# A change to a kernel

A Trainium2 kernel in Tile for eight cores. Each change is traced through the code before it is run; then its result is given, and at the end why.

## The inputs

From the reference program:

~~~python
kernel_name = 'mk_adaln_d1_jaxref_r8_88c12a'
_drawn_inputs = setup_float32
def setup_float32(seed: int=0):
    np.random.seed(seed)
    _w = jnp.asarray
    def _L0_attn_setup():
        import math
        import jax, jax.numpy as jnp
        import numpy as np
        B, T, D = (2, 256, 256)
        NH, NKV = (32, 8)
        HD = D // NH
        key = jax.random.key(0)
        kx, kq, kk, kv, ko = jax.random.split(key, 5)
        s = 1.0 / math.sqrt(D)
        return {'x': jax.random.normal(kx, (B, T, D), dtype=jnp.float32), 'wq': jax.random.normal(kq, (D, NH * HD), dtype=jnp.float32) * s, 'wk': jax.random.normal(kk, (D, NKV * HD), dtype=jnp.float32) * s, 'wv': jax.random.normal(kv, (D, NKV * HD), dtype=jnp.float32) * s, 'wo': jax.random.normal(ko, (NH * HD, D), dtype=jnp.float32) * s}
    _L0_attn_in = _L0_attn_setup()
    def _L0_ffn_setup():
        import jax, jax.numpy as jnp
        import numpy as np
        TOP_K = 4
        key = jax.random.key(0)
        ks = jax.random.split(key, 8)
        B, S, D, E, H, HS = (2, 256, 256, 16, 128, 512)
        scaled = lambda k, shape, fan: jax.random.normal(k, shape, jnp.float32) * fan ** (-0.5)
        return {'x': jax.random.normal(ks[0], (B, S, D), jnp.float32), 'w_router': scaled(ks[1], (D, E), D), 'we1': scaled(ks[2], (E, D, H), D), 'we3': scaled(ks[3], (E, D, H), D), 'we2': scaled(ks[4], (E, H, D), H), 'ws1': scaled(ks[5], (D, HS), D), 'ws3': scaled(ks[6], (D, HS), D), 'ws2': scaled(ks[7], (HS, D), HS)}
    _L0_ffn_in = _L0_ffn_setup()
    _L0_c = _w((lambda *s: np.random.randn(*s).astype(np.float32) * 0.05)(2, 256))
    _L0_wmod = _w((lambda *s: np.random.randn(*s).astype(np.float32) * 0.05)(256, 6 * 256) * 256 ** (-0.5))
    _d = {'L0_attn_x': _L0_attn_in['x'], 'L0_attn_wq': _L0_attn_in['wq'], 'L0_attn_wk': _L0_attn_in['wk'], 'L0_attn_wv': _L0_attn_in['wv'], 'L0_attn_wo': _L0_attn_in['wo'], 'L0_ffn_w_router': _L0_ffn_in['w_router'], 'L0_ffn_we1': _L0_ffn_in['we1'], 'L0_ffn_we3': _L0_ffn_in['we3'], 'L0_ffn_we2': _L0_ffn_in['we2'], 'L0_ffn_ws1': _L0_ffn_in['ws1'], 'L0_ffn_ws3': _L0_ffn_in['ws3'], 'L0_ffn_ws2': _L0_ffn_in['ws2'], 'L0_c': _L0_c, 'L0_wmod': _L0_wmod}
    _x0 = _d['L0_attn_x']
    _d['L0_attn_x'] = jax.random.normal(jax.random.fold_in(jax.random.key(0), 1), (2, 1024, 256), dtype=_x0.dtype)
    del _x0
    return _d
def setup_float32(seed=0):
    import zlib
    import numpy as np
    out = dict(_drawn_inputs(seed))
    spreads = {}
    factors = {}
    for name, (base, spread) in spreads.items():
        noise = np.random.default_rng([zlib.crc32(name.encode()), seed]).standard_normal(out[name].shape)
        drawn = base * np.exp(spread * noise) if base else spread * noise
        out[name] = jnp.asarray(drawn.astype(out[name].dtype))
    for name, factor in factors.items():
        out[name] = (out[name] * factor).astype(out[name].dtype)
    return out
def setup_inputs():
    return {k: jnp.asarray(v).astype(jnp.bfloat16) for k, v in setup_float32(0).items()}
~~~

## The kernel

This version passes the check below.

~~~python
import concourse.bass as bass
from concourse import mybir
from concourse.libnrt import (
    PhysicalAddress,
    get_dma_mask_from_physical,
    logical_to_physical_core_id,
)
BF = mybir.dt.bfloat16
F32 = mybir.dt.float32
ACT = mybir.ActivationFunctionType
ALU = mybir.AluOpType
AX = mybir.AxisListType
ENG = mybir.EngineType
ALL8 = ("core_a", "core_b", "hbm")
QUAD = ("core_b", "hbm")
EPS = 1e-5
def input_shard_spec():
    return {
        "L0_attn_x": ("core_a", None, None),
        "L0_c": ("core_a", None),
        "L0_attn_wq": (None, QUAD),
        "L0_attn_wk": (None, QUAD),
        "L0_attn_wv": (None, QUAD),
    }
def core_plan(arm):
    me = arm.logical
    base = me - me % 8
    phys = [
        logical_to_physical_core_id(base + r, arm.node_id_4, trn_type="TRN2")
        for r in range(8)
    ]
    masks = [get_dma_mask_from_physical(phys[me % 8], p) for p in phys]
    return me % 8, phys, masks
def pick(mask, n, taken=0):
    free = [e for e in range(16) if (mask & ~taken) >> e & 1]
    assert len(free) >= n
    return sum(1 << e for e in free[:n])
CHUNKS = [[(0, 1), (2, 3)], [(4, 5)], [(6, 7)]]
def kernel(tc, ins, outs):
    nc = tc.nc
    x_d = ins["L0_attn_x"]
    out_d = outs[0]
    V, S, G, T, SY = nc.vector, nc.scalar, nc.gpsimd, nc.tensor, nc.sync
    n_of = [sum(32 * len(g) for g in c) for c in CHUNKS]
    where = {}
    for ci, c in enumerate(CHUNKS):
        off = 0
        for g in c:
            for qi in g:
                where[qi] = (ci, g, off)
            off += 32 * len(g)
    pid = SY.partition_id()
    rq = pid % 4
    with (
        tc.sbuf_pool(name="const", bufs=1) as cp,
        tc.sbuf_pool(name="work", bufs=2) as wp,
        tc.psum_pool(name="ps_s", bufs=2) as ps_s,
        tc.psum_pool(name="ps_o", bufs=1) as ps_o,
        tc.psum_pool(name="ps_m", bufs=3) as ps_m,
    ):
        yall = [cp.tile([n, 4, 64], BF, name=f"yall{i}") for i, n in enumerate(n_of)]
        gath = [cp.tile([n, 8, 256], BF, name=f"gath{i}") for i, n in enumerate(n_of)]
        def mt(shape, dt, name):
            return ps_m.tile(shape, dt, name=name, tag="m")
        xsb = cp.tile([128, 8, 256], BF, name="xsb")
        xt = x_d[0].rearrange("(t p) d -> p t d", p=128)
        ccol = cp.tile([128, 2], BF, name="ccol")
        wqr = cp.tile([128, 2, 64], BF, name="wqr")
        wkr = cp.tile([128, 2, 16], BF, name="wkr")
        wv = cp.tile([128, 2, 16], BF, name="wv")
        wmod = cp.tile([128, 2, 1536], BF, name="wmod")
        wmv = ins["L0_wmod"].rearrange("(p k) c -> p k c", k=2)
        SY.dma_start(out=xsb[:, 0:1, :], in_=xt[:, 0:1, :])
        S.dma_start(out=ccol[:], in_=ins["L0_c"].rearrange("o (p k) -> (o p) k", k=2))
        SY.dma_start(out=wmod[:, :, 0:512], in_=wmv[:, :, 0:512])
        S.dma_start(out=wqr[:], in_=ins["L0_attn_wq"].rearrange("(p k) c -> p k c", k=2))
        SY.dma_start(out=xsb[:, 1:4, :], in_=xt[:, 1:4, :])
        S.dma_start(out=wkr[:], in_=ins["L0_attn_wk"].rearrange("(p k) c -> p k c", k=2))
        S.dma_start(out=wv[:], in_=ins["L0_attn_wv"].rearrange("(p k) c -> p k c", k=2))
        SY.dma_start(out=xsb[:, 4:8, :], in_=xt[:, 4:8, :])
        wo = cp.tile([128, 2, 256], BF, name="wo")
        wr = cp.tile([128, 2, 2, 16], BF, name="wr")
        w1 = cp.tile([128, 16, 2, 128], BF, name="w1")
        w3 = cp.tile([128, 16, 2, 128], BF, name="w3")
        w2 = cp.tile([128, 16, 256], BF, name="w2")
        s1 = cp.tile([128, 2, 512], BF, name="s1")
        s3 = cp.tile([128, 2, 512], BF, name="s3")
        s2 = cp.tile([128, 4, 256], BF, name="s2")
        SY.dma_start(out=wmod[:, :, 512:1536], in_=wmv[:, :, 512:1536])
        SY.dma_start(out=wo[:], in_=ins["L0_attn_wo"].rearrange("(p k) c -> p k c", k=2))
        for h in range(2):
            SY.dma_start(out=wr[:, :, h, :], in_=ins["L0_ffn_w_router"].rearrange("(p k) c -> p k c", k=2))
        SY.dma_start(out=s1[:], in_=ins["L0_ffn_ws1"].rearrange("(p k) c -> p k c", k=2))
        SY.dma_start(out=s3[:], in_=ins["L0_ffn_ws3"].rearrange("(p k) c -> p k c", k=2))
        xres = []
        for ci, c in enumerate(CHUNKS):
            t = cp.tile([n_of[ci], 256], BF, name=f"xres{ci}")
            off = 0
            for g in c:
                L = 32 * len(g)
                xv = x_d[0, 128 * g[0] : 128 * g[0] + 4 * L, :].rearrange("(r i) d -> r i d", r=4)
                SY.dma_start(out=t[off : off + L, :], in_=xv[bass.ds(rq, 1), :, :].rearrange("o i d -> (o i) d"))
                off += L
            xres.append(t)
        SY.dma_start(out=w1[:], in_=ins["L0_ffn_we1"].rearrange("e (p k) h -> p e k h", k=2))
        SY.dma_start(out=w3[:], in_=ins["L0_ffn_we3"].rearrange("e (p k) h -> p e k h", k=2))
        SY.dma_start(out=s2[:], in_=ins["L0_ffn_ws2"].rearrange("(e p) d -> p e d", p=128))
        SY.dma_start(out=w2[:], in_=ins["L0_ffn_we2"].rearrange("e p d -> p e d"))
        identf = cp.tile([128, 128], F32, name="identf")
        ident = cp.tile([128, 128], BF, name="ident")
        causal = cp.tile([128, 128], BF, name="causal")
        mhalf = cp.tile([128, 2], F32, name="mhalf")
        V.memset(mhalf[:], -0.5)
        wqp = cp.tile([128, 2, 4, 128], BF, name="wqp")
        wkp = cp.tile([128, 2, 128], BF, name="wkp")
        V.memset(wqp[:], 0.0)
        V.memset(wkp[:], 0.0)
        vaug = cp.tile([128, 8, 2, 32], BF, name="vaug")
        V.memset(vaug[:], 0.0)
        V.memset(vaug[:, :, :, 8:9], 1.0)
        G.memset(identf[:], 1.0)
        G.affine_select(out=identf[:], in_=identf[:], pattern=[[-1, 128]], compare_op=ALU.is_equal, fill=0.0, base=0, channel_multiplier=1)
        V.tensor_copy(ident[:], identf[:])
        onecol = cp.tile([128, 1], F32, name="onecol")
        iv = identf[:].rearrange("p (c z) -> p z c", z=32)
        V.reduce_sum(onecol[:], iv[:, 8, :], axis=AX.X)
        fold = cp.tile([128, 2, 9], BF, name="fold")
        iw = ident[:].rearrange("p (t g z) -> p t g z", g=2, z=32)
        for t in range(2):
            for kk in range(2):
                V.tensor_scalar_mul(
                    wqp[:, kk, :, 64 * t : 64 * t + 64].rearrange("p j (g z) -> p j g z", z=32)[:, :, :, 0:8],
                    wqr[:, kk, :].rearrange("p (g j d) -> p j g d", g=2, j=4), 1.0)
                G.tensor_scalar_mul(
                    wqp[:, kk, :, 64 * t : 64 * t + 64].rearrange("p j (g z) -> p j g z", z=32)[:, :, :, 16:24],
                    wqr[:, kk, :].rearrange("p (g j d) -> p j g d", g=2, j=4), -1.0)
            kv = wkp[:, :, 64 * t : 64 * t + 64].rearrange("p k (g z) -> p k g z", z=32)
            ks = wkr[:].rearrange("p k (g d) -> p k g d", g=2)
            V.tensor_copy(kv[:, :, :, 0:8], ks)
            G.tensor_scalar_mul(kv[:, :, :, 16:24], ks, -1.0)
        G.memset(causal[:], 3.0e38)
        G.affine_select(out=causal[:], in_=causal[:], pattern=[[1, 128]], compare_op=ALU.is_ge, fill=0.0, base=0, channel_multiplier=-1)
        th_c = cp.tile([128, 2], F32, name="th_c")
        sc = cp.tile([128, 2], F32, name="sc")
        sch = cp.tile([128, 2], F32, name="sch")
        sc_hi = cp.tile([128, 2], BF, name="sc_hi")
        sc_lo = cp.tile([128, 2], BF, name="sc_lo")
        S.activation(th_c[:], ccol[:], ACT.Tanh, scale=0.5)
        V.scalar_tensor_tensor(sc[:], th_c[:], 1.0, ccol[:], op0=ALU.add, op1=ALU.mult)
        V.tensor_scalar_mul(sch[:], sc[:], 0.5)
        V.tensor_copy(sc_hi[:], sch[:])
        def vecs(secs, name):
            mvp = mt([128, 4], F32, "mvp")
            for m, sec in enumerate(secs):
                wsec = wmod[:, :, 256 * sec : 256 * sec + 256].rearrange("p k (c l) -> p k l c", l=2)
                for l in range(2):
                    for k in range(2):
                        T.matmul(mvp[:, 2 * m + l : 2 * m + l + 1], lhsT=wsec[:, k, l, :], rhs=sc_hi[:, k : k + 1], start=(k == 0), stop=(k == 1))
            mv = cp.tile([128, 4], F32, name=name)
            V.tensor_copy(mv[:, 0:2], mvp[:, 0:2])
            V.tensor_scalar_add(mv[:, 2:4], mvp[:, 2:4], 1.0)
            return mv
        schb = cp.tile([128, 2, 2, 128], BF, name="schb")
        def gate(sec, name):
            gp = mt([128, 256], F32, "gp")
            n = 0
            for part in range(2):
                for k in range(2):
                    T.matmul(gp[:], lhsT=schb[:, part, k, :], rhs=wmod[:, k, 256 * sec : 256 * sec + 256], start=(n == 0), stop=(n == 3))
                    n += 1
            mag = wp.tile([128, 256], F32, name="mag")
            sg = wp.tile([128, 256], F32, name="sg")
            o = cp.tile([128, 256], F32, name=name)
            S.activation(mag[:], gp[:], ACT.Abs, scale=2.0)
            V.tensor_scalar(sg[:], gp[:], 0.0, 0.5, op0=ALU.is_ge, op1=ALU.subtract)
            V.scalar_tensor_tensor(o[:], mag[:], 0.5, sg[:], op0=ALU.max, op1=ALU.mult)
            return o
        qt = cp.tile([128, 4, 1024], BF, name="qt")
        kt = cp.tile([128, 1024], BF, name="kt")
        blocks = [(0,), (1,), (2, 3), (4, 5), (6, 7)]
        stq = cp.tile([128, 8], F32, name="stq")
        stk = cp.tile([128, 5], F32, name="stk")
        def pre(bi, mv):
            tiles = blocks[bi]
            L = len(tiles)
            t0, n = tiles[0], 128 * L
            tok = slice(128 * t0, 128 * t0 + n)
            mvs = wp.tile([128, 2, 2], F32, name="mvs")
            for i, t in enumerate(tiles):
                st = wp.tile([128, 6], F32, name="st")
                V.bn_stats(st[:], xsb[:, t, :])
                V.bn_aggr(mvs[:, i, :], st[:])
            ve = wp.tile([128, 2], F32, name="ve")
            rstd = wp.tile([128, 2], F32, name="rstd")
            G.tensor_scalar_add(ve[:, :L], mvs[:, :L, 1], EPS)
            G.tensor_tensor(rstd[:, :L], ve[:, :L], mhalf[:, :L], op=ALU.pow)
            xn = wp.tile([128, 2, 256], BF, name="xn")
            for i, t in enumerate(tiles):
                V.tensor_scalar(xn[:, i, :], xsb[:, t, :], mvs[:, i, 0:1], rstd[:, i : i + 1], op0=ALU.subtract, op1=ALU.mult)
            hp = mt([128, 2, 256], BF, "hp")
            for i in range(L):
                xv = xn[:, i, :].rearrange("p (c k) -> p k c", k=2)
                for k in range(2):
                    T.transpose(hp[:, k, 128 * i : 128 * i + 128], xv[:, k, :], ident[:])
            ht = wp.tile([128, 2, 256], BF, name="ht")
            for k in range(2):
                if bi < 2:
                    S.activation(ht[:, k, :n], hp[:, k, :n], ACT.Identity, bias=mv[:, k : k + 1], scale=mv[:, 2 + k : 3 + k])
                else:
                    V.tensor_scalar(ht[:, k, :n], hp[:, k, :n], mv[:, 2 + k : 3 + k], mv[:, k : k + 1], op0=ALU.mult, op1=ALU.add)
            kp = mt([128, 256], F32, "kp")
            for k in range(2):
                T.matmul(kp[:, :n], lhsT=wkp[:, k, :], rhs=ht[:, k, :n], start=(k == 0), stop=(k == 1))
            V.tensor_scalar(kt[:, tok], kp[:, :n], onecol[:], -1.0e30, op0=ALU.add, op1=ALU.max, accum_out=stk[:, bi : bi + 1])
            for h in range(L):
                js = range(4 // L * h, 4 // L * h + 4 // L)
                qp = mt([128, 4 // L, n], F32, "qp")
                for i, j in enumerate(js):
                    for k in range(2):
                        T.matmul(qp[:, i, :], lhsT=wqp[:, k, j, :], rhs=ht[:, k, :n], start=(k == 0), stop=(k == 1))
                V.tensor_scalar(qt[:, js[0] : js[-1] + 1, tok], qp[:], 0.0, -1.0e30, op0=ALU.add, op1=ALU.max, accum_out=stq[:, t0 + h : t0 + h + 1])
            vp = mt([128, 2, 2, 8], F32, "vp")
            for i in range(L):
                for k in range(2):
                    T.matmul(vp[:, i, :, :], lhsT=ht[:, k, 128 * i : 128 * i + 128], rhs=wv[:, k, :], start=(k == 0), stop=(k == 1))
            V.tensor_copy(vaug[:, t0 : t0 + L, :, 0:8], vp[:, :L])
        scale = 8.0 ** -0.5
        def scores(un, qi, c):
            sp = ps_s.tile([128, 2, 512], F32, name="sp")
            for g in range(2):
                r = 32 * (2 * (un % 2) + g)
                T.matmul(
                    sp[:, g, :].rearrange("p (j q) -> p j q", j=4), lhsT=kt[r : r + 9, 128 * c : 128 * c + 128],
                    rhs=qt[r : r + 9, :, 128 * qi : 128 * qi + 128], start=True, stop=True)
            p = wp.tile([128, 2, 512], BF, name="p", bufs=6)
            S.activation(p[:], sp[:], ACT.Exp, scale=scale)
            if c == qi:
                pv = p[:].rearrange("p g (j q) -> p (g j) q", q=128)
                V.tensor_tensor(pv, pv, causal[:].unsqueeze(1).broadcast_to([128, 8, 128]), op=ALU.min)
            return p
        def values(op, qi, c, p):
            for g in range(2):
                o = 32 * (2 * (c % 2) + g)
                T.matmul(
                    op[o : o + 32, :], lhsT=vaug[:, c, g, :], rhs=p[:, g, :],
                    start=(c < 2), stop=(c + 2 > qi), skip_group_check=True)
        ybuf = {}
        def finish_q(op, qi):
            rows = 128 if qi else 64
            osb = wp.tile([128, 512], BF, name="osb")
            V.tensor_copy(osb[:rows, :], op[:rows, :])
            tp = mt([128, 4, 2, 9], F32, "tp")
            for j in range(4):
                T.matmul(tp[:, j, :, :], lhsT=osb[:rows, 128 * j : 128 * j + 128], rhs=fold[:rows, :, :], start=True, stop=True)
            ci, grp, off = where[qi]
            i = grp.index(qi)
            if i == 0:
                ybuf[grp] = wp.tile([128, 2, 64], BF, name="y")
            y = ybuf[grp]
            rec = wp.tile([128, 4, 2, 1], F32, name="rec")
            V.reciprocal(rec[:], tp[:, :, :, 8:9])
            yv = y[:, i, :].rearrange("p (g j d) -> p j g d", g=2, j=4)
            for g in range(2):
                V.tensor_tensor(yv[:, :, g, :], tp[:, :, g, 0:8], rec[:, :, g, :].broadcast_to([128, 4, 8]), op=ALU.mult)
            return i == len(grp) - 1
        def send_y(cc, sem, grp):
            ci, _, off = where[grp[0]]
            y = ybuf[grp]
            L = 32 * len(grp)
            for arm in tc.SwitchCoreId([ENG.Pool], n=256):
                rank, phys, masks = core_plan(arm)
                b4, s = rank - rank % 4, rank % 4
                taken, trs = 0, []
                for r in range(4):
                    m = pick(masks[b4 + r], 4, taken)
                    taken |= m
                    pa = PhysicalAddress.from_phys(phys[b4 + r])
                    lo = L * r % 128
                    trs.append(bass.RemoteDMATransfer(
                        dma_engine_mask=m,
                        srcs=[y[lo : lo + L, L * r // 128, :]],
                        dsts=[bass.Dst(yall[ci][off : off + L, s, :], rid=pa.rid, pnc=pa.pnc, write_sem=sem.sem)],
                    ))
                cc.remote_dma_fused(trs)
        folds = {}
        def ffn(cc, ci):
            n = n_of[ci]
            W = 128 // n
            cc.wait_inc(ysem[ci], 16 * len(CHUNKS[ci]), acquire=[yall[ci][:]])
            yield
            ytp = mt([128, 2, n], BF, "ytp")
            yv = yall[ci][:].rearrange("p s e -> p (s e)").rearrange("p (c k) -> p k c", k=2)
            for k in range(2):
                T.transpose(ytp[:, k, :], yv[:, k, :], ident[:n, :n])
            yt = wp.tile([128, 2, n], BF, name="yt")
            V.tensor_copy(yt[:], ytp[:])
            ap = mt([n, 256], F32, "ap")
            for k in range(2):
                T.matmul(ap[:], lhsT=yt[:, k, :], rhs=wo[:, k, :], start=(k == 0), stop=(k == 1))
            x1 = wp.tile([n, 256], F32, name="x1")
            V.tensor_tensor(x1[:], ap[:], ga[:n, :], op=ALU.mult)
            V.tensor_tensor(x1[:], x1[:], xres[ci][:], op=ALU.add)
            yield
            st = wp.tile([n, 6], F32, name="st2")
            mv2 = wp.tile([n, 2], F32, name="mv2")
            V.bn_stats(st[:], x1[:])
            V.bn_aggr(mv2[:], st[:])
            ve = wp.tile([n, 1], F32, name="ve2")
            rstd = wp.tile([n, 1], F32, name="rstd2")
            G.tensor_scalar_add(ve[:], mv2[:, 1:2], EPS)
            G.tensor_tensor(rstd[:], ve[:], mhalf[:n, 0:1], op=ALU.pow)
            yield
            xn = wp.tile([n, 256], BF, name="xn2")
            V.tensor_scalar(xn[:], x1[:], mv2[:, 0:1], rstd[:], op0=ALU.subtract, op1=ALU.mult)
            hp = mt([128, 2, n], BF, "hp2")
            xv = xn[:].rearrange("p (c k) -> p k c", k=2)
            for k in range(2):
                T.transpose(hp[:, k, :], xv[:, k, :], ident[:n, :n])
            ht = wp.tile([128, 2, n], BF, name="ht2")
            for k in range(2):
                V.tensor_scalar(ht[:, k, :], hp[:, k, :], mvb[:, 2 + k : 3 + k], mvb[:, k : k + 1], op0=ALU.mult, op1=ALU.add)
            yield
            lp = mt([128, 16], F32, "lp")
            wrv = wr[:].rearrange("p k h e -> p k (h e)")
            for w in range(W):
                for k in range(2):
                    T.matmul(lp[w * n : w * n + n, :], lhsT=ht[:, k, :], rhs=wrv[:, k, w * 16 // W : w * 16 // W + 16], start=(k == 0), stop=(k == 1), skip_group_check=True)
            cw = wp.tile([128, 16], F32, name="cw")
            def router():
                lg = wp.tile([128, 16], F32, name="lg")
                V.tensor_copy(lg[:], lp[:])
                m8 = wp.tile([128, 8], F32, name="m8")
                V.max(m8[:], lg[:])
                nm = wp.tile([128, 1], F32, name="nm")
                V.tensor_scalar_mul(nm[:], m8[:, 0:1], -1.0)
                ex = wp.tile([128, 16], F32, name="ex")
                S.activation(ex[:], lg[:], ACT.Exp, bias=nm[:])
                em = wp.tile([128, 16], F32, name="em")
                sm = wp.tile([128, 1], F32, name="sm")
                V.scalar_tensor_tensor(em[:], lg[:], m8[:, 3:4], ex[:], op0=ALU.is_ge, op1=ALU.mult, accum_out=sm[:])
                rs = wp.tile([128, 1], F32, name="rs")
                V.reciprocal(rs[:], sm[:])
                V.tensor_scalar(cw[:], em[:], rs[:], 0.4, op0=ALU.mult, op1=ALU.mult)
            ne, ns = 16 // W, 4 // W
            groups = [list(range(ne, ne + ns))] + [list(range(e, min(e + 4, ne))) for e in range(0, ne, 4)]
            gt = wp.tile([128, ne + ns, 128], BF, name="gt")
            def half(t, we, ws, slots):
                for k in range(2):
                    for w in range(W):
                        if slots[0] >= ne:
                            rhs = ws[:, k, 128 * ns * w : 128 * ns * w + 128 * ns]
                            o = t[w * n : w * n + n, : 128 * ns]
                        else:
                            e0 = w * ne + slots[0]
                            rhs = we[:, e0 : e0 + len(slots), k, :]
                            o = t[w * n : w * n + n, : 128 * len(slots)].rearrange("p (e h) -> p e h", h=128)
                        T.matmul(o, lhsT=ht[:, k, :], rhs=rhs, start=(k == 0), stop=(k == 1), skip_group_check=True)
            def turn(slots, gg):
                w_ = len(slots)
                gp = mt([128, 4, 128], BF, "gp2")
                for i in range(w_):
                    T.transpose(gp[:, i, :], gg[:, 128 * i : 128 * i + 128], ident[:])
                V.tensor_copy(gt[:, slots[0] : slots[0] + w_, :], gp[:, :w_, :])
            prev = None
            for gi, slots in enumerate(groups):
                wd = 128 * len(slots)
                a = mt([128, 512], F32, "a")
                half(a, w1, s1, slots)
                th = wp.tile([128, 512], F32, name="th")
                S.activation(th[:, :wd], a[:, :wd], ACT.Tanh, scale=0.5)
                yield
                b = mt([128, 512], F32, "b")
                half(b, w3, s3, slots)
                if gi == 0:
                    router()
                yield
                u = wp.tile([128, 512], BF, name="u")
                V.scalar_tensor_tensor(u[:, :wd], th[:, :wd], 1.0, a[:, :wd], op0=ALU.add, op1=ALU.mult)
                gg = wp.tile([128, 512], BF, name="gg")
                if slots[0] >= ne:
                    V.scalar_tensor_tensor(gg[:, :wd], u[:, :wd], 0.1, b[:, :wd], op0=ALU.mult, op1=ALU.mult)
                else:
                    for i, sl in enumerate(slots):
                        c = slice(128 * i, 128 * i + 128)
                        V.scalar_tensor_tensor(gg[:, c], u[:, c], cw[:, sl : sl + 1], b[:, c], op0=ALU.mult, op1=ALU.mult)
                yield
                if prev:
                    turn(*prev)
                    yield
                prev = (slots, gg)
            turn(*prev)
            yield
            acc = mt([128, 256], F32, "moe")
            order = [sl for grp in groups for sl in grp]
            for i, sl in enumerate(order):
                for w in range(W):
                    rw = w2[:, w * ne + sl, :] if sl < ne else s2[:, w * ns + sl - ne, :]
                    T.matmul(acc[w * n : w * n + n, :], lhsT=gt[:, sl, w * n : w * n + n], rhs=rw, start=(i == 0), stop=(i == ne + ns - 1), skip_group_check=True)
                if i % 4 == 3:
                    yield
            xo = wp.tile([n, 256], BF, name="xo")
            if W == 1:
                t2 = wp.tile([128, 256], F32, name="t2f")
                V.tensor_tensor(t2[:], acc[:], gb[:], op=ALU.mult)
                V.tensor_tensor(xo[:], t2[:], x1[:], op=ALU.add)
            else:
                t2 = wp.tile([128, 256], BF, name="t2")
                V.tensor_tensor(t2[:], acc[:], gb[:], op=ALU.mult)
                if W not in folds:
                    f = cp.tile([128, n], BF, name=f"fold{W}")
                    V.tensor_tensor(f[:], ident[:, 0:n], ident[:, n : 2 * n], op=ALU.add)
                    for w in range(2, W):
                        V.tensor_tensor(f[:], f[:], ident[:, w * n : w * n + n], op=ALU.add)
                    folds[W] = f
                fp = mt([n, 256], F32, "fp")
                T.matmul(fp[:], lhsT=folds[W][:], rhs=t2[:], start=True, stop=True)
                V.tensor_tensor(xo[:], fp[:], x1[:], op=ALU.add)
            send_out(cc, osem[ci], ci, xo)
            store(cc, osem[ci], ci)
        def send_out(cc, sem, ci, xo):
            for arm in tc.SwitchCoreId([ENG.Pool], n=256):
                rank, phys, masks = core_plan(arm)
                pa = PhysicalAddress.from_phys(phys[0])
                cc.remote_dma_fused([bass.RemoteDMATransfer(
                    dma_engine_mask=pick(masks[0], 8),
                    srcs=[xo[:]],
                    dsts=[bass.Dst(gath[ci][:, rank, :], rid=pa.rid, pnc=pa.pnc, write_sem=sem.sem)],
                )])
        def store(cc, sem, ci):
            for arm in tc.SwitchCoreId([ENG.Pool, ENG.SP], n=256):
                rank, phys, masks = core_plan(arm)
                if rank == 0:
                    cc.wait_inc(sem, 64, acquire=[gath[ci][:]])
                    off = 0
                    for g in CHUNKS[ci]:
                        L = 32 * len(g)
                        for b in range(2):
                            ov = out_d[b, 128 * g[0] : 128 * g[0] + 4 * L, :].rearrange("(s i) d -> i s d", s=4)
                            SY.dma_start(out=ov, in_=gath[ci][off : off + L, 4 * b : 4 * b + 4, :])
                        off += L
        with tc.collective(
            replica_groups=[list(range(8))],
            shared_outs=[t[:] for t in yall + gath],
            sems=2 * len(CHUNKS),
        ) as cc:
            ysem, osem = cc.sems[: len(CHUNKS)], cc.sems[len(CHUNKS) :]
            mva = vecs((0, 1), "mva")
            pre(0, mva)
            V.tensor_tensor(fold[:], iw[:, 0, :, 0:9], iw[:, 1, :, 0:9], op=ALU.add)
            pre(1, mva)
            bg = []
            def prep():
                nonlocal ga, gb, mvb
                V.tensor_copy(schb[:, 0, :, :], sc_hi[:].unsqueeze(2).broadcast_to([128, 2, 128]))
                V.tensor_tensor(sc_lo[:], sch[:], sc_hi[:], op=ALU.subtract)
                V.tensor_copy(schb[:, 1, :, :], sc_lo[:].unsqueeze(2).broadcast_to([128, 2, 128]))
                for bi in range(2, len(blocks)):
                    pre(bi, mva)
                    yield
                ga = gate(2, "ga")
                yield
                mvb = vecs((3, 4), "mvb")
                yield
                gb = gate(5, "gb")
            ga = gb = mvb = None
            bg.append(prep())
            next(bg[0])
            units = [(qi, c) for qi in range(8) for c in range(qi + 1)]
            ops = {}
            pend = []
            def flush():
                for qi, c, p in pend:
                    if c == 0:
                        ops[qi] = ps_o.tile([128, 512], F32, name="op")
                    values(ops[qi], qi, c, p)
                    if c == qi and finish_q(ops[qi], qi):
                        ci, grp, off = where[qi]
                        send_y(cc, ysem[ci], grp)
                        if grp == CHUNKS[ci][-1]:
                            bg.append(ffn(cc, ci))
                pend.clear()
            for un, (qi, c) in enumerate(units):
                p = scores(un, qi, c)
                if len(pend) == 2:
                    flush()
                pend.append((qi, c, p))
                for _ in range(2):
                    while bg:
                        try:
                            next(bg[0])
                            break
                        except StopIteration:
                            bg.pop(0)
            flush()
            for b in bg:
                for _ in b:
                    pass
~~~

## The check

Each version is built for the chip and then run in the instruction-level simulator with its race detector on. The run must end, and the outputs must be finite and agree with the reference within bounds. A version can fail by a data race, a semaphore race, a deadlock, NaN or inf, wrong values, a read of memory that it has not written, or a refusal by the build. The simulator fills memory that was never written with NaN and refuses most reads of bytes that still belong to an earlier tile. Tile gives a tile its slot at its first write; tiles of one tag take their slots in the order in which the code first writes them, while other ready work may be reordered; a deadlock over slots is found when the kernel is built.

## Change 1, to the kernel above

~~~diff
--- before.py
+++ after.py
@@ -108,10 +108,9 @@
         SY.dma_start(out=w2[:], in_=ins["L0_ffn_we2"].rearrange("e p d -> p e d"))
         identf = cp.tile([128, 128], F32, name="identf")
         ident = cp.tile([128, 128], BF, name="ident")
-        causal = cp.tile([128, 128], BF, name="causal")
         mhalf = cp.tile([128, 2], F32, name="mhalf")
         V.memset(mhalf[:], -0.5)
-        wqp = cp.tile([128, 2, 4, 128], BF, name="wqp")
+        wqp = cp.tile([128, 2, 2, 128], BF, name="wqp")
         wkp = cp.tile([128, 2, 128], BF, name="wkp")
         V.memset(wqp[:], 0.0)
         V.memset(wkp[:], 0.0)
@@ -128,18 +127,14 @@
         iw = ident[:].rearrange("p (t g z) -> p t g z", g=2, z=32)
         for t in range(2):
             for kk in range(2):
-                V.tensor_scalar_mul(
-                    wqp[:, kk, :, 64 * t : 64 * t + 64].rearrange("p j (g z) -> p j g z", z=32)[:, :, :, 0:8],
-                    wqr[:, kk, :].rearrange("p (g j d) -> p j g d", g=2, j=4), 1.0)
-                G.tensor_scalar_mul(
-                    wqp[:, kk, :, 64 * t : 64 * t + 64].rearrange("p j (g z) -> p j g z", z=32)[:, :, :, 16:24],
-                    wqr[:, kk, :].rearrange("p (g j d) -> p j g d", g=2, j=4), -1.0)
+                qd = wqp[:, kk, :, 64 * t : 64 * t + 64].rearrange("p j (g z) -> p j g z", z=32)
+                qs = wqr[:, kk, :].rearrange("p (g t j d) -> p t j g d", g=2, t=2, j=2)[:, t]
+                V.tensor_copy(qd[:, :, :, 0:8], qs)
+                G.tensor_scalar_mul(qd[:, :, :, 16:24], qs, -1.0)
             kv = wkp[:, :, 64 * t : 64 * t + 64].rearrange("p k (g z) -> p k g z", z=32)
             ks = wkr[:].rearrange("p k (g d) -> p k g d", g=2)
             V.tensor_copy(kv[:, :, :, 0:8], ks)
             G.tensor_scalar_mul(kv[:, :, :, 16:24], ks, -1.0)
-        G.memset(causal[:], 3.0e38)
-        G.affine_select(out=causal[:], in_=causal[:], pattern=[[1, 128]], compare_op=ALU.is_ge, fill=0.0, base=0, channel_multiplier=-1)
         th_c = cp.tile([128, 2], F32, name="th_c")
         sc = cp.tile([128, 2], F32, name="sc")
         sch = cp.tile([128, 2], F32, name="sch")
@@ -175,12 +170,12 @@
             V.tensor_scalar(sg[:], gp[:], 0.0, 0.5, op0=ALU.is_ge, op1=ALU.subtract)
             V.scalar_tensor_tensor(o[:], mag[:], 0.5, sg[:], op0=ALU.max, op1=ALU.mult)
             return o
-        qt = cp.tile([128, 4, 1024], BF, name="qt")
+        qt = cp.tile([128, 2, 1024], BF, name="qt")
         kt = cp.tile([128, 1024], BF, name="kt")
         blocks = [(0,), (1,), (2, 3), (4, 5), (6, 7)]
-        stq = cp.tile([128, 8], F32, name="stq")
+        stq = cp.tile([128, 5], F32, name="stq")
         stk = cp.tile([128, 5], F32, name="stk")
-        def pre(bi, mv):
+        def pre(bi):
             tiles = blocks[bi]
             L = len(tiles)
             t0, n = tiles[0], 128 * L
@@ -196,7 +191,8 @@
             G.tensor_tensor(rstd[:, :L], ve[:, :L], mhalf[:, :L], op=ALU.pow)
             xn = wp.tile([128, 2, 256], BF, name="xn")
             for i, t in enumerate(tiles):
-                V.tensor_scalar(xn[:, i, :], xsb[:, t, :], mvs[:, i, 0:1], rstd[:, i : i + 1], op0=ALU.subtract, op1=ALU.mult)
+                (V if bi < 2 else G).tensor_scalar(xn[:, i, :], xsb[:, t, :], mvs[:, i, 0:1], rstd[:, i : i + 1], op0=ALU.subtract, op1=ALU.mult)
+            yield
             hp = mt([128, 2, 256], BF, "hp")
             for i in range(L):
                 xv = xn[:, i, :].rearrange("p (c k) -> p k c", k=2)
@@ -205,38 +201,39 @@
             ht = wp.tile([128, 2, 256], BF, name="ht")
             for k in range(2):
                 if bi < 2:
-                    S.activation(ht[:, k, :n], hp[:, k, :n], ACT.Identity, bias=mv[:, k : k + 1], scale=mv[:, 2 + k : 3 + k])
+                    S.activation(ht[:, k, :n], hp[:, k, :n], ACT.Identity, bias=mva[:, k : k + 1], scale=mva[:, 2 + k : 3 + k])
                 else:
-                    V.tensor_scalar(ht[:, k, :n], hp[:, k, :n], mv[:, 2 + k : 3 + k], mv[:, k : k + 1], op0=ALU.mult, op1=ALU.add)
+                    V.tensor_scalar(ht[:, k, :n], hp[:, k, :n], mva[:, 2 + k : 3 + k], mva[:, k : k + 1], op0=ALU.mult, op1=ALU.add)
+            yield
             kp = mt([128, 256], F32, "kp")
             for k in range(2):
                 T.matmul(kp[:, :n], lhsT=wkp[:, k, :], rhs=ht[:, k, :n], start=(k == 0), stop=(k == 1))
             V.tensor_scalar(kt[:, tok], kp[:, :n], onecol[:], -1.0e30, op0=ALU.add, op1=ALU.max, accum_out=stk[:, bi : bi + 1])
-            for h in range(L):
-                js = range(4 // L * h, 4 // L * h + 4 // L)
-                qp = mt([128, 4 // L, n], F32, "qp")
-                for i, j in enumerate(js):
-                    for k in range(2):
-                        T.matmul(qp[:, i, :], lhsT=wqp[:, k, j, :], rhs=ht[:, k, :n], start=(k == 0), stop=(k == 1))
-                V.tensor_scalar(qt[:, js[0] : js[-1] + 1, tok], qp[:], 0.0, -1.0e30, op0=ALU.add, op1=ALU.max, accum_out=stq[:, t0 + h : t0 + h + 1])
+            qp = mt([128, 2, 256], F32, "qp")
+            for j in range(2):
+                for k in range(2):
+                    T.matmul(qp[:, j, :n], lhsT=wqp[:, k, j, :], rhs=ht[:, k, :n], start=(k == 0), stop=(k == 1))
+            V.tensor_scalar(qt[:, :, tok], qp[:, :, :n], 0.0, -1.0e30, op0=ALU.add, op1=ALU.max, accum_out=stq[:, bi : bi + 1])
             vp = mt([128, 2, 2, 8], F32, "vp")
             for i in range(L):
                 for k in range(2):
                     T.matmul(vp[:, i, :, :], lhsT=ht[:, k, 128 * i : 128 * i + 128], rhs=wv[:, k, :], start=(k == 0), stop=(k == 1))
             V.tensor_copy(vaug[:, t0 : t0 + L, :, 0:8], vp[:, :L])
-        scale = 8.0 ** -0.5
-        def scores(un, qi, c):
+            yield
+        scale = 0.5 * 8.0 ** -0.5
+        def scores(qi, c):
             sp = ps_s.tile([128, 2, 512], F32, name="sp")
-            for g in range(2):
-                r = 32 * (2 * (un % 2) + g)
-                T.matmul(
-                    sp[:, g, :].rearrange("p (j q) -> p j q", j=4), lhsT=kt[r : r + 9, 128 * c : 128 * c + 128],
-                    rhs=qt[r : r + 9, :, 128 * qi : 128 * qi + 128], start=True, stop=True)
-            p = wp.tile([128, 2, 512], BF, name="p", bufs=6)
+            for t in range(2):
+                for g in range(2):
+                    r = 32 * (2 * t + g)
+                    T.matmul(
+                        sp[:, g, 256 * t : 256 * t + 256].rearrange("p (j q) -> p j q", j=2), lhsT=kt[r : r + 32, 128 * c : 128 * c + 128],
+                        rhs=qt[r : r + 32, :, 128 * qi : 128 * qi + 128], start=True, stop=True)
+            p = wp.tile([128, 2, 512], BF, name="p", bufs=8)
             S.activation(p[:], sp[:], ACT.Exp, scale=scale)
             if c == qi:
                 pv = p[:].rearrange("p g (j q) -> p (g j) q", q=128)
-                V.tensor_tensor(pv, pv, causal[:].unsqueeze(1).broadcast_to([128, 8, 128]), op=ALU.min)
+                G.affine_select(out=pv, in_=pv, pattern=[[0, 8], [1, 128]], compare_op=ALU.is_ge, fill=0.0, base=0, channel_multiplier=-1)
             return p
         def values(op, qi, c, p):
             for g in range(2):
@@ -249,6 +246,8 @@
             rows = 128 if qi else 64
             osb = wp.tile([128, 512], BF, name="osb")
             V.tensor_copy(osb[:rows, :], op[:rows, :])
+            return osb, rows
+        def make_y(osb, rows, qi):
             tp = mt([128, 4, 2, 9], F32, "tp")
             for j in range(4):
                 T.matmul(tp[:, j, :, :], lhsT=osb[:rows, 128 * j : 128 * j + 128], rhs=fold[:rows, :, :], start=True, stop=True)
@@ -366,9 +365,9 @@
                 wd = 128 * len(slots)
                 a = mt([128, 512], F32, "a")
                 half(a, w1, s1, slots)
+                yield
                 th = wp.tile([128, 512], F32, name="th")
                 S.activation(th[:, :wd], a[:, :wd], ACT.Tanh, scale=0.5)
-                yield
                 b = mt([128, 512], F32, "b")
                 half(b, w3, s3, slots)
                 if gi == 0:
@@ -444,54 +443,80 @@
             sems=2 * len(CHUNKS),
         ) as cc:
             ysem, osem = cc.sems[: len(CHUNKS)], cc.sems[len(CHUNKS) :]
-            mva = vecs((0, 1), "mva")
-            pre(0, mva)
-            V.tensor_tensor(fold[:], iw[:, 0, :, 0:9], iw[:, 1, :, 0:9], op=ALU.add)
-            pre(1, mva)
-            bg = []
-            def prep():
-                nonlocal ga, gb, mvb
-                V.tensor_copy(schb[:, 0, :, :], sc_hi[:].unsqueeze(2).broadcast_to([128, 2, 128]))
-                V.tensor_tensor(sc_lo[:], sch[:], sc_hi[:], op=ALU.subtract)
-                V.tensor_copy(schb[:, 1, :, :], sc_lo[:].unsqueeze(2).broadcast_to([128, 2, 128]))
-                for bi in range(2, len(blocks)):
-                    pre(bi, mva)
+            with tc.manual_schedule(engines={ENG.PE, ENG.Activation}):
+                pres = [pre(bi) for bi in range(len(blocks))]
+                next(pres[0])
+                mva = vecs((0, 1), "mva")
+                next(pres[0])
+                next(pres[1])
+                next(pres[0])
+                V.tensor_tensor(fold[:], iw[:, 0, :, 0:9], iw[:, 1, :, 0:9], op=ALU.add)
+                next(pres[1])
+                def prep():
+                    nonlocal ga, gb, mvb
+                    next(pres[1])
+                    next(pres[2])
                     yield
-                ga = gate(2, "ga")
-                yield
-                mvb = vecs((3, 4), "mvb")
-                yield
-                gb = gate(5, "gb")
-            ga = gb = mvb = None
-            bg.append(prep())
-            next(bg[0])
-            units = [(qi, c) for qi in range(8) for c in range(qi + 1)]
-            ops = {}
-            pend = []
-            def flush():
-                for qi, c, p in pend:
-                    if c == 0:
-                        ops[qi] = ps_o.tile([128, 512], F32, name="op")
-                    values(ops[qi], qi, c, p)
-                    if c == qi and finish_q(ops[qi], qi):
-                        ci, grp, off = where[qi]
-                        send_y(cc, ysem[ci], grp)
-                        if grp == CHUNKS[ci][-1]:
-                            bg.append(ffn(cc, ci))
-                pend.clear()
-            for un, (qi, c) in enumerate(units):
-                p = scores(un, qi, c)
-                if len(pend) == 2:
-                    flush()
-                pend.append((qi, c, p))
-                for _ in range(2):
+                    for bi in range(2, len(blocks)):
+                        next(pres[bi])
+                        if bi + 1 < len(blocks):
+                            next(pres[bi + 1])
+                        yield
+                        next(pres[bi])
+                        if bi == 2:
+                            V.tensor_copy(schb[:, 0, :, :], sc_hi[:].unsqueeze(2).broadcast_to([128, 2, 128]))
+                            V.tensor_tensor(sc_lo[:], sch[:], sc_hi[:], op=ALU.subtract)
+                            V.tensor_copy(schb[:, 1, :, :], sc_lo[:].unsqueeze(2).broadcast_to([128, 2, 128]))
+                        yield
+                    ga = gate(2, "ga")
+                    yield
+                    mvb = vecs((3, 4), "mvb")
+                    yield
+                    gb = gate(5, "gb")
+                ga = gb = mvb = None
+                bg = [prep()]
+                units = [(qi, c) for qi in range(8) for c in range(qi + 1)]
+                ops = {}
+                pend, todo = [], []
+                def flush():
+                    qi = pend[0][0]
+                    batch = [w for w in pend if w[0] == qi][:2]
+                    if len(batch) < 2 and batch[0][1] != qi:
+                        return
+                    del pend[: len(batch)]
+                    for _, c, p in batch:
+                        if c == 0:
+                            ops[qi] = ps_o.tile([128, 512], F32, name="op")
+                        values(ops[qi], qi, c, p)
+                    if c == qi:
+                        todo.append((qi, finish_q(ops[qi], qi)))
+                def after():
+                    while todo:
+                        qi, (osb, rows) = todo.pop(0)
+                        if make_y(osb, rows, qi):
+                            ci, grp, off = where[qi]
+                            send_y(cc, ysem[ci], grp)
+                            if grp == CHUNKS[ci][-1]:
+                                bg.append(ffn(cc, ci))
+                def background():
                     while bg:
                         try:
                             next(bg[0])
-                            break
+                            return
                         except StopIteration:
                             bg.pop(0)
-            flush()
-            for b in bg:
-                for _ in b:
-                    pass
+                for un, (qi, c) in enumerate(units):
+                    p = scores(qi, c)
+                    after()
+                    if len(pend) >= 2:
+                        flush()
+                    pend.append((qi, c, p))
+                    background()
+                    if un > 12:
+                        background()
+                while pend:
+                    flush()
+                    after()
+                for b in bg:
+                    for _ in b:
+                        pass
~~~

### Trace

1. The diff, in order.
 - `causal` goes. `wqp` shrinks to `[128,2,2,128]` and is filled through `qd`/`qs`.
 - `qt` becomes `[128,2,1024]` and `stq` `[128,5]`.
 - `pre` becomes a generator with three yields. Its `xn` goes to Pool for `bi >= 2`, and one `qp` tile (tag "m") replaces the loop over `h`.
 - `scores` uses four row groups of 32 into `sp`, scale halved. `p` gets 8 buffers, and the mask becomes a Pool `affine_select`.
 - `finish_q` is split, with `make_y` run later. The ffn's Tanh moves behind its yield.
 - The driver runs under `tc.manual_schedule` for PE and Activation.

2. Query packing. `qs` views 64 columns as g=2, t=2, j=2, d=8 and picks t, leaving `p j g d` = [128,2,2,8]. `qd[:, :, :, 0:8]` has the same shape. Partition block 64t+32g of `qt` therefore holds head j'=2t+j of group g in rows 0..7, its negative in 16..23, and zero elsewhere. `wqp` is fully cleared by `V.memset(wqp[:], 0.0)` first. These are SBUF operands on V and G, which is legal.

3. Is the 32-row contraction still q·k? `kt` rows 0..7 hold k, row 8 holds `onecol`=1, rows 16..23 hold -k, and the rest are 0. `qt` row 8 is 0. The sum is q·k + (-q)(-k) = 2 q·k, and `scale = 0.5 * 8.0 ** -0.5` takes the factor back. Output columns 256t+128j+q equal 128(2t+j)+q, the layout that `make_y` reads with j=4. The values agree.

4. Mask. `pattern=[[0, 8], [1, 128]]` with `channel_multiplier=-1` keeps q - key >= 0 and fills 0. That is the same triangle as `causal`. It writes SBUF `p` in place from Pool, no PSUM, and Exp output is finite either way.

5. Who writes `kt`/`qt` before each score? `pre` stages are: `xn`; `ht`; then kt, qt and vaug. Before the loop `pres[0]` gets three `next`s and `pres[1]` two, and `mva` is assigned before the second stage of either.
 - un=0 (0,0) reads tile 0: ready. Its background runs `pres[1]` stage 3 and `pres[2]` stage 1.
 - un=1 reads tile 1: ready. Background: `pres[2]` stage 2, `pres[3]` stage 1. At un=2 comes `pres[2]` stage 3, so tiles 2 and 3 exist before un=3 (2,0).
 - un=4 finishes block 3 and un=6 block 4; tile 4 is first a query at un=10. `ga` comes at un=7, `mvb` at un=8, `gb` at un=9. The first ffn is appended at un=11. Each name is set before its reader.

6. `flush`. At un=2, pend is [(0,0),(1,0)]; the batch is [(0,0)], and c==qi lets it pass. At un=3, [(1,0),(1,1)] goes as a pair. At un=7, the single (2,2). Units of one qi are consecutive, so the early return never meets a pend that cannot grow, and the tail holds two units of qi=7. At most three `p` tiles are live against 8 buffers. `ps_o` has one buffer; the `osb` copy is written in the same flush, ahead of the next `op`.

7. Tag "m", three slots, with PE now in written order. Worst place: ffn's gi=0, where `lp`, `a` and then `b` are live, and the new yield lets a `tp` from `make_y` come between `a` and `b`. `b` then waits for `tp`, which its own reciprocal and multiplies on V release; their matmuls precede `b` on PE. After `b`, `router()` releases `lp` with no yield between. Tanh waits only on `a`, already issued. In later groups `a`, `b` and one `tp` fit, and `turn` comes after `gg` has consumed `a` and `b`. No cycle appears.

8. `qp` is [128,2,256] F32 = 2048 bytes, one bank. Each j finishes its k=0,1 group before the next `start`, and only `:n` is read. `stq` column `bi` goes to 4 of 5. For `xn` (2 buffers), blocks bi and bi+1 are live together, which fits. The Pool `tensor_scalar` reads SBUF only.

9. PSUM in `scores`. Banks: sp 2×2, op 1, m 3, eight in all. `sp[:, g, :]` is 512 F32, exactly one bank per g. The new writes in issue order are:
 - t=0,g=0: r=0, bank 0, columns 0..255
 - t=0,g=1: r=32, bank 1
 - t=1,g=0: r=64, bank 0, columns 256..511
 - t=1,g=1: r=96, bank 1

 Can the first and third be in flight together? Each contracts 32 partitions from a different start, hence they sit in different row tiles. The Trainium skill's TensorE page states that matmuls in distinct row groups run concurrently, starting about 4 ns apart, while N=256 streams for about 107 ns warm. Both write all 128 output partitions, so all four quadrants of bank 0 are shared.

10. Does anything order that pair? Both are PE writes to one tile, so they get only queue order. The skill's PSUM page says different row tiles may not access the same bank at the same time, that software must synchronise them, and that the hardware raises PSUM_COLLISION even on different columns. Nothing between the two, no semaphore and no full-array matmul, separates them. The old code wrote one row tile per bank: r=32(2(un%2)+g), with the two-buffer `sp` also alternating by un, so a bank always met the same row tile. The loop over `t`, in place of the removed `un % 2`, took that property away.

11. The other shared-bank PE writes are safe from this. `values` uses K=128 with different column tiles, which the skill permits. `lp` and `acc` do the same. `make_y` with rows=64 keeps one row position.

12. Weighing. Values, readiness, slots and masks close. What remains is the same-bank write from row tiles 0 and 64 (and 32 and 96), present in every unit from un=0 on every schedule. Whether the detector models row-tile concurrency is not settled by the printed lines, so a pass stays possible. If it does, the first failure is the bank conflict in the first `scores`.

Verdict before the run: it fails with a data race (chance of passing: 42 in 100).

### Result

The version failed with a data race.

~~~text
concourse.bass_interp.WorkerRaceCondition: Worker process crashed during simulation: 1 (exit code 1), 2 (exit code 1), 3 (exit code 1), 4 (exit code 1), 5 (exit code 1), 6 (exit code 1), 7 (exit code 1), 8 (exit code 1)
Worker 1 raised bass_rust.PsumBankConflict: PSUM bank conflict (core 0): PE WRITE(sp_263) and the earlier PE WRITE(sp_263) both use PSUM bank 0, partitions 0-31, and nothing orders them: the earlier instruction is PE instruction #42 and engine PE is only synchronized with PE instructions through #32. PSUM collision: two Tensor Engine matmuls from different row tiles (stationary operands at SBUF partitions 0 and 64, tiling mode 32x128) write the same PSUM bank quadrant (partitions 0-127 and 0-127) without ordering. The PE array runs different row tiles of one tiling mode concurrently; on trn2 t [cut]
Prior Instruction I-264 :  PE Matmult wait:S[DVE_88]>=39 out=[dt.float32@sp_263_set:[[1024, 128], [1, 256]]] in=[dt.bfloat16@qt_195_set:[[2048, 32], [1024, 2], [1, 128]], dt.bfloat16@kt_196_set:[[1024, 32], [1, 128]]] start_tensor_calc=True stop_tensor_calc=True tile_size=(32, 128) tile_position=(0, 0) ldweights=False  layer=timed_kernel
Current Instruction I-266 :  PE Matmult out=[dt.float32@sp_263_set+256:[[1024, 128], [1, 256]]] in=[dt.bfloat16@qt_195_set+131072:[[2048, 32], [1024, 2], [1, 128]], dt.bfloat16@kt_196_set+65536:[[1024, 32], [1, 128]]] start_tensor_calc=True stop_tensor_calc=True tile_size=(32, 128) tile_position=(64, 0) ldweights=False  layer=timed_kernel
Prior Instruction Traceback:
File "kernel.py", line 509, in kernel
p = scores(qi, c)
File "kernel.py", line 229, in scores
T.matmul(
~~~

## Trying a fix

Steps 9 and 10 found this fault. The message's sp_263 writes, I-264 at tile_position (0, 0) and I-266 at (64, 0), are t=0 and t=1 of g=0: both write bank 0 over all partitions, I-266 at offset 256, with PE synchronized only through #32. A repair must keep row tiles t=0 and t=1 out of one bank; g=1 needs it too.

~~~diff
--- before.py
+++ after.py
@@ -223,13 +223,13 @@
         scale = 0.5 * 8.0 ** -0.5
         def scores(qi, c):
-            sp = ps_s.tile([128, 2, 512], F32, name="sp")
+            p = wp.tile([128, 2, 512], BF, name="p", bufs=8)
             for t in range(2):
+                sp = ps_s.tile([128, 2, 512], F32, name="sp")
                 for g in range(2):
                     r = 32 * (2 * t + g)
                     T.matmul(
-                        sp[:, g, 256 * t : 256 * t + 256].rearrange("p (j q) -> p j q", j=2), lhsT=kt[r : r + 32, 128 * c : 128 * c + 128],
+                        sp[:, g, 0:256].rearrange("p (j q) -> p j q", j=2), lhsT=kt[r : r + 32, 128 * c : 128 * c + 128],
                         rhs=qt[r : r + 32, :, 128 * qi : 128 * qi + 128], start=True, stop=True)
-            p = wp.tile([128, 2, 512], BF, name="p", bufs=8)
-            S.activation(p[:], sp[:], ACT.Exp, scale=scale)
+                S.activation(p[:, :, 256 * t : 256 * t + 256], sp[:, :, 0:256], ACT.Exp, scale=scale)
             if c == qi:
                 pv = p[:].rearrange("p g (j q) -> p (g j) q", q=128)
~~~

Each t gets its own two-bank sp tile, so a bank meets one row tile per tile, and reuse of a slot waits for the Exp that read it. PSUM stays at 4 + 1 + 3 banks, and only written columns are read. Each unit now takes two sp tiles and two Exp instructions, in an order that needs no later release. The main risk is a second fault behind the first, since the run stopped in the first scores; the trace's other steps make that less likely. Chance of passing: 80 in 100.

The patched version passed the check.

The run confirms that separate `sp` tiles for t=0 and t=1 remove the conflict, and no second fault showed; the patched version was not run on a chip. The patch cures the fault for g=0 and g=1 alike. The "must" before the diff is too strict: an ordering between the two row tiles' writes, such as a wait on completion of the first, would also repair the fault, and separate banks are the repair chosen here. The patch gives up the single Exp per unit and half of each `sp` bank. The two `sp` buffers can no longer hold two whole units, since each now holds half of one. The packed `qt` and `wqp` stay.

## Why change 1 failed

The deciding rule is in the Trainium skill's PSUM page: different row tiles must not write one bank at the same time, and queue order does not prevent it. Before the change, `r = 32 * (2 * (un % 2) + g)` was fixed for each `g` within a unit, so each bank of an `sp` tile had one row tile.

A chip would be harmed: the PSUM page measured error 1004 for such writes at 4 or more columns, and here there are 256.

The trace in hindsight. Steps 9 and 10 decided it, with the right pair and banks. Step 6 holds: at un=3 `flush` takes (1,0) and (1,1) before (2,0) is appended, so `pend` never holds more than two units and the next `scores` makes a third `p`. At un=6 `pend` holds only (2,2) before (3,0) is appended, so nothing is flushed, and the single goes at un=7. Step 7 is loose in "the new yield": the old code also had a yield between `a` and `b`, and only the Tanh moved across it. The open doubt of step 12, whether the detector models concurrent row tiles, is settled: it does. The patched version keeps the driver and `flush` of the change as they were, and it passed.

To carry over. When a change packs several small-K matmuls into one PSUM tile, list for each bank the start partitions of the operands that write it; two different row groups of one tiling mode in one bank and quadrant need an ordering beyond the PE queue.
